# A change to a kernel

A Trainium2 kernel in raw Bass. Each change is traced through the code before it is run; then its result is given, and at the end why.

## The inputs

From the reference program:

~~~python
kernel_name = 'mk_conv_preact_d2_conv_nhwc256_f8c1e7'
~~~

The reference program's inputs, by name, type and shape:

~~~text
x: float32 [1, 128, 256, 256]
L0_conv_ln_w: float32 [128, 256, 256]
L0_conv_ln_b: float32 [128, 256, 256]
L0_conv_wq: float32 [256, 128]
L0_conv_wk: float32 [256, 128]
L0_conv_wv: float32 [256, 128]
L0_conv_wb: float32 [4, 128]
L0_conv_wg_w: float32 [256, 128]
L0_conv_wg_b: float32 [256]
L0_conv_wrep_w: float32 [128, 256]
L0_conv_wrep_b: float32 [128]
L1_conv_nonbatched_bias: float32 [1, 8, 256, 256]
L1_conv_Wq: float32 [256, 256]
L1_conv_Wk: float32 [256, 256]
L1_conv_Wv: float32 [256, 256]
L1_conv_Wg: float32 [256, 256]
L1_conv_gating_bias: float32 [256]
L1_conv_Wo: float32 [256, 256]
L1_conv_bo: float32 [256]
~~~

## The kernel

This version passes the check below. Parts that the changes do not touch are left out, as marked.

~~~python
from contextlib import ExitStack
import concourse.bass as bass
from concourse import mybir
ALU = mybir.AluOpType
ACT = mybir.ActivationFunctionType
AX = mybir.AxisListType
F32 = mybir.dt.float32
F16 = mybir.dt.float16
P = 128
BANK = 512
BIG = 3.0e38
GROUPS = 32
EPS_NORM = 1e-5
def wait(eng, sem, value):
    if isinstance(value, int) and value <= 0:
        return
    eng.wait_ge(sem, value)
def each_row(eng, rows, blk, row):
    n = rows // blk
# ... lines 20 to 29 left out
def copied(eng, S, r, h, nh):
    mine = [n for n in range(nh) if (n in BY_DVE[nh]) == (h in BY_DVE[nh])]
    wait(eng, S["ptv" if h in BY_DVE[nh] else "pt"], r * len(mine) + mine.index(h) + 1)
def two_layers(nc, x, ln_w, ln_b, wq0, wk0, wv0, wg0, wb0, wg0_b, wrep, wrep_b,
               pair_bias1, wq1, wk1, wv1, wg1, wg1_b, wo1, bo1, ident, out):
    C, H, W = x.shape
    JT = W // P
    NH0 = wb0.shape[1]
    D0 = wq0.shape[1] // NH0
    NH1 = pair_bias1.shape[0]
    D1 = wq1.shape[1] // NH1
    D = W
    MT = wq0.shape[1] // P
    GS = W // GROUPS
    COUNT = float(C * H * GS)
    SCALE0 = float(D0) ** -0.5
    SCALE1 = float(D1) ** -0.5
    QR = 4
    CH = QR * W
    NCH = H // QR
    PR = 2
    PW = PR * W
    NP = H // PR
    NR1 = C
    BW = 32
    with ExitStack() as ctx:
        def sb(name, shape, dt=F32):
            return ctx.enter_context(nc.sbuf_tensor(name, shape, dt))
        def sem(name):
            return ctx.enter_context(nc.semaphore(name))
        ps = ctx.enter_context(nc.psum_tensor("ps", [P, 8, BANK], F32))
# ... lines 61 to 66 stand in the diff
        ones = sb("ones", [P, P])
        wq0_sb, wk0_sb = (sb(n, [P, MT * P]) for n in ("wq0_sb", "wk0_sb"))
        wb0_sb = sb("wb0_sb", [P, BW])
        gb0 = sb("gb0", [P, MT])
        gb1 = sb("gb1", [P, MT])
        rb0 = sb("rb0", [P, 1])
        split0 = {n: sb(f"{n}0_parts", [P, 2, MT * P], F16) for n in "qkvg"}
        split1 = {n: sb(f"{n}1_parts", [P, 2, MT, D], F16) for n in "qkvg"}
        wrep_sb = sb("wrep_sb", [P, MT, C])
        wo1_parts = sb("wo1_parts", [P, 2, MT, D], F16)
        bo1_sb = sb("bo1_sb", [P, JT, D])
        nbias0 = sb("nbias0", [P, NH0, JT, W])
        nbias1 = sb("nbias1", [P, NH1, JT, W])
        abuf = sb("abuf", [P, 3, 2, CH])
        ya, sq = (sb(n, [P, 2, CH]) for n in ("ya", "sq"))
        prod = sb("prod", [3 * BW, 2, CH])
        sum0 = sb("sum0", [P, 2, CH])
        bias_parts = nc.dram_tensor("bias_parts", [3, NH0, H, W], F32, kind="Internal").ap()
# ... lines 85 to 88 left out
        mean_r, rstd_r = sb("mean_r", [P, PR, W]), sb("rstd_r", [P, PR, W])
        parts_sb = abuf[:].rearrange("p a n (m t k) -> p a (n m) t k", t=JT, k=W)
        x_in, w_in, b_in, xln, xres, x1 = (
            sb(n, [P, 2, PW]) for n in ("x_in", "w_in", "b_in", "xln", "xres", "x1"))
        wq1_sb, wk1_sb, wv1_sb, wg1_sb = (buf[:, n].rearrange("p (t d) -> p t d", t=MT)
                                          for buf in (w_in, b_in) for n in range(2))
        wv0_sb, wg0_sb = (xln[:, 0, n * MT * P:(n + 1) * MT * P] for n in range(2))
        wo1_sb = xln[:, 1].rearrange("p (t d) -> p t d", t=MT)
# ... lines 97 to 99 left out
        qk_sb = sb("qk_sb", [P, 2, 4, MT, W], F16)
        HH0, HH1 = P // D0, P // D1
        stacked = sb("stacked", [P, 2, HH1, 2, MT, W], F16)
        stacked1 = stacked[:]
        th_sb = sb("th_sb", [P, 2, MT, W])
        v_sb = sb("v_sb", [P, 2, JT, MT * P])
        p_sb = sb("p_sb", [P, 4, JT, W])
        pT_sb = sb("pT_sb", [P, NH1, JT, W])
        nmax = sb("nmax", [P, 2, 2 * NH1])
        rsum = sb("rsum", [P, 2, 2 * NH1])
        rinv = sb("rinv", [P, 2 * NH1])
        rwide = sb("rwide", [P, JT, MT * P])
        gr_sb = sb("gr_sb", [P, MT, W])
        og_sb = sb("og_sb", [P, MT, W])
        og_parts = sb("og_parts", [P, 2, MT, W], F16)
        late = [pT_sb[:].rearrange("p (a n h) t k -> p a n (h t k)", a=2, n=2)[:, a] for a in range(2)]
        late.append(p_sb[:].rearrange("p (n h) t k -> p n (h t k)", n=2))
        xa, wa, ba = ([abuf[:, a, 0], abuf[:, a, 1], late[a][:, 0], late[a][:, 1]] for a in range(3))
        r_in, xn, r_b, y_sb = (buf[:, n].rearrange("p (b t d) -> p b t d", b=2, t=JT)
                               for buf in (ya, sq) for n in range(2))
        xnT = sb("xnT", [P, 2, MT, W], F16)
        x1_dram = nc.dram_tensor("x1_dram", [C, H, W], F32, kind="Internal").ap()
# ... lines 122 to 135 left out
        def layer_sems(n):
            names = ("s", "t", "av", "q", "k", "v", "g", "r", "out", "max", "exp", "qh", "qe", "kh", "ke", "ve", "ge",
                     "pt", "ptv", "den", "wide", "gr", "gate", "oh", "oe", "fin", "xh", "nstep", "ln", "sstep", "res", "xt", "xte", "seen")
            return {k: sem(f"l{n}_{k}") for k in names}
        S0, S1 = layer_sems(0), layer_sems(1)
        l1_stacked = [[sem(f"l1_stacked{par}_{hh}") for hh in range(P // D1)] for par in range(2)]
        c_loaded = [sem("c_loaded0"), sem("c_loaded1")]
        c_stored = [sem("c_stored0"), sem("c_stored1")]
# ... lines 144 to 152 left out
        x1_l = x1_dram.rearrange("b (t l) d -> b l t d", t=JT)
        out_l = out.rearrange("b (t l) d -> b l t d", t=JT)
        weight_loads = [
            (ident_sb[:], ident), (wq0_sb[:], wq0), (wk0_sb[:], wk0), (wv0_sb[:], wv0), (wg0_sb[:], wg0),
            (wrep_sb[:], wrep.rearrange("(t p) o -> p t o", p=P)),
            (gb0[:], wg0_b), (gb1[:], wg1_b), (rb0[:], wrep_b),
# ... lines 159 to 164 left out
        weight_loads += [(bo1_sb[:, t, :], bo1.partition_broadcast(P)) for t in range(JT)]
        weight_loads += [(nbias1[:, h], pair_bias1[h].rearrange("(t p) k -> p t k", p=P)) for h in range(NH1)]
# ... lines 167 to 171 left out
        def _(sp):
            sp.wait_ge(consts_set, 1)
            sp.dma_start(wb0_sb[:, 0:NH0], wb0).then_inc(wb0_in, 16)
            def load_chunk(n, k):
                wait(sp, a_mm, n - 3)
                sp.sem_inc(sp_seen, 1)
                wait(sp, a_sum, n * 2 - 4)
# ... lines 179 to 181 left out
            def store_products(n, par):
                wait(sp, a_out, n + 1)
                for a in range(3):
                    sp.dma_start(parts_c[n, a], prod[a * BW:a * BW + NH0, par]).then_inc(a_stored[par], 16)
# ... lines 186 to 207 left out
            for a in range(3):
                for t in range(JT):
# ... lines 210 to 212 left out
            def load_pair(p, par):
                wait(sp, S0["res"], p - 1)
# ... lines 215 to 217 left out
            def store_pair(p, par):
                wait(sp, S0["fin"], p * 2 + 2)
                sp.dma_start(x1_p[p], x1[:, par]).then_inc(c_stored[par], 16)
            def row0(b, k, prv, cur, nxt):
                r = b * 4 + k
                if cur and k % 2 == 0 and not (isinstance(b, int) and b * 2 + k // 2 + 2 >= NP):
                    load_pair(b * 2 + k // 2 + 2, k // 2)
                if prv and cur and k % 2 == 1 and not (isinstance(b, int) and b * 2 + k // 2 < 1):
# ... lines 226 to 231 left out
            for par in range(2):
                sp.wait_ge(c_stored[par], 16 * (NP // 2))
            def load_row(r, par):
                wait(sp, S1["res"], r - 1)
                sp.dma_start(r_in[:, par], x1_l[r]).then_inc(e_loaded[par], 16)
            def store_row(r, par):
                wait(sp, S1["fin"], r + 1)
                sp.dma_start(out_l[r], y_sb[:, par]).then_inc(e_stored[par], 16)
            def row1(b, k, prv, cur, nxt):
# ... lines 241 to 243 left out
                if cur and not (isinstance(r, int) and r + 2 >= NR1):
                    load_row(r + 2, k)
                if nxt:
                    par = (k + 1) % 2
                    sp.wait_ge(S1["ke"], r + 2)
                    for hh in range(HH1):
                        for n in range(HH1):
                            q, k_ = n // 2, 2 + n % 2
                            sp.dma_start(stacked1[n * D1:(n + 1) * D1, par, hh],
                                         qk_sb[hh * D1:(hh + 1) * D1, par, q:k_ + 1:k_ - q]
                                         ).then_inc(l1_stacked[par][hh], 16)
# ... lines 255 to 261 left out
        def _(pool):
# ... lines 263 to 266 left out
            nc.gpsimd.tensor_scalar(nbias1[:], nbias1[:], -1.0, 0.0, ALU.mult, ALU.add).then_inc(setup_done, 1)
            nc.gpsimd.tensor_scalar(gb0[:], gb0[:], 0.5, 0.0, ALU.mult, ALU.add).then_inc(setup_done, 1)
            nc.gpsimd.tensor_scalar(gb1[:], gb1[:], 0.5, 0.0, ALU.mult, ALU.add).then_inc(setup_done, 1)
            nc.gpsimd.tensor_scalar(wv0_sb[:], wv0_sb[:], 0.5, 0.0, ALU.mult, ALU.add).then_inc(split_step, 1)
            nc.gpsimd.tensor_scalar(wv1_sb[:], wv1_sb[:], 0.5, 0.0, ALU.mult, ALU.add).then_inc(split_step, 1)
            pool.wait_ge(split_step, 2)
            whole = [(wq0_sb, split0["q"]), (wk0_sb, split0["k"]), (wv0_sb, split0["v"]), (wg0_sb, split0["g"]),
                     (wq1_sb, split1["q"]), (wk1_sb, split1["k"]), (wv1_sb, split1["v"]), (wg1_sb, split1["g"]),
                     (wo1_sb, wo1_parts)]
            for w, parts in whole:
                nc.gpsimd.tensor_scalar(parts[:, 0], w[:], 1.0, 0.0, ALU.mult, ALU.add).then_inc(split_step, 1)
            pool.wait_ge(split_step, 2 + len(whole))
            for w, parts in whole:
                last = nc.gpsimd.tensor_tensor(parts[:, 1], w[:], parts[:, 0], ALU.subtract)
            last.then_inc(setup_done, 1)
            mean, rstd = mean_r[:].rearrange("p r j -> p (r j)"), rstd_r[:].rearrange("p r j -> p (r j)")
            def norm_pair(i, par):
                p = i * 2 + par
                pool.wait_ge(c_loaded[par], i * 48 + 48)
                wait(pool, S0["v"], p * 2 - 2)
# ... lines 287 to 292 left out
                nc.gpsimd.tensor_tensor(xln[:, par], xln[:, par], b_in[:, par], ALU.add).then_inc(S0["nstep"], 1)
                pool.wait_ge(S0["nstep"], p * 5 + 4)
                pool.sem_inc(S0["seen"], 1)
                nc.gpsimd.tensor_scalar(xparts[:, par, 0], xln[:, par], 1.0, 0.0, ALU.mult, ALU.add
                                        ).then_inc(S0["nstep"], 1)
                pool.wait_ge(S0["nstep"], p * 5 + 5)
                nc.gpsimd.tensor_tensor(xparts[:, par, 1], xln[:, par], xparts[:, par, 0], ALU.subtract
                                        ).then_inc(S0["ln"], 1)
            def sum_pair(i, par):
                p = i * 2 + par
                wait(pool, S0["fin"], p * 2 + 2)
                wait(pool, S0["sstep"], p * 3)
                nc.gpsimd.tensor_tensor(sqr[:], x1[:, par], x1[:, par], ALU.mult).then_inc(S0["sstep"], 1)
                nc.gpsimd.tensor_tensor(sum1[:, 0], sum1[:, 0], x1[:, par], ALU.add).then_inc(S0["sstep"], 1)
                pool.wait_ge(S0["sstep"], p * 3 + 1)
                nc.gpsimd.tensor_tensor(sum1[:, 1], sum1[:, 1], sqr[:], ALU.add).then_inc(S0["sstep"], 1)
            def residual_pair(i, par):
                p = i * 2 + par
                wait(pool, S0["fin"], p * 2 - 2)
                pool.sem_inc(S0["seen"], 1)
                nc.gpsimd.tensor_scalar(xres[:, par], x_in[:, par], 1.0, rb0[:, 0:1], ALU.mult, ALU.add
                                        ).then_inc(S0["res"], 1)
# ... lines 315 to 325 left out
            mean1 = mean_r[:, 0:1, :].to_broadcast([P, JT, D])
            rstd1 = rstd_r[:, 0:1, :].to_broadcast([P, JT, D])
            def norm_row(i, par):
                r = i * 2 + par
                pool.wait_ge(e_loaded[par], i * 16 + 16)
                wait(pool, S1["xt"], r - 1)
                nc.gpsimd.tensor_tensor(xn[:, par], r_in[:, par], mean1, ALU.subtract).then_inc(S1["nstep"], 1)
                pool.wait_ge(S1["nstep"], r + 1)
                nc.gpsimd.tensor_tensor(xn[:, par], xn[:, par], rstd1, ALU.mult).then_inc(S1["ln"], 1)
            def residual_row(r, par):
                wait(pool, S1["fin"], r - 1)
                nc.gpsimd.tensor_tensor(r_b[:, par], r_in[:, par], bo1_sb[:], ALU.add).then_inc(S1["res"], 1)
            def split_outputs(r):
                wait(pool, S1["gate"], r + 1)
                pool.sem_inc(S1["seen"], 1)
                nc.gpsimd.tensor_scalar(og_parts[:, 0], og_sb[:], 1.0, 0.0, ALU.mult, ALU.add).then_inc(S1["oh"], 1)
                pool.wait_ge(S1["oh"], r + 1)
                nc.gpsimd.tensor_tensor(og_parts[:, 1], og_sb[:], og_parts[:, 0], ALU.subtract).then_inc(S1["oe"], 1)
# ... lines 344 to 362 left out
        def _(pe):
            mm = nc.tensor.matmul
            PARTS = ((0, 0), (0, 1), (1, 0))
            def products(i, k):
                n, par = i * 4 + k, k % 2
                wait(pe, a_out, n - 1)
                pe.wait_ge(a_loaded[k], i * 48 + 48)
                pe.wait_ge(a_prod, n + 1)
                for half in range(CH // BANK):
                    cols = slice(half * BANK, (half + 1) * BANK)
                    for a, src in enumerate((ya[:, par], wa[k], ba[k])):
                        last = mm(psA[par][a * BW:(a + 1) * BW, half, :], wb0_sb[:], src[:, cols],
                                  start=True, stop=True)
                last.then_inc(a_mm, 1)
            pe.wait_ge(wb0_in, 16)
            for k in range(4):
                products(0, k)
            with pe.Fori(1, NCH // 4) as i:
                for k in range(4):
                    products(i, k)
            def totals(k):
                pe.wait_ge(st_red, 2 * k + 2)
                mm(ps[:, 4, 0:2 * GROUPS], ones[:], gsum[:].rearrange("p s g -> p (s g)"),
                   start=True, stop=True).then_inc(st_mm, 1)
            pe.wait_ge(consts_set, CONSTS)
            totals(0)
            pe.wait_ge(weights_in, WEIGHTS)
# ... lines 390 to 404 stand in the diff
                g = r * NH1 + h
                m, hh = h % MT, h // MT
                if m == 0:
                    pe.wait_ge(l1_stacked[par][hh], nth * (16 * HH1))
                wait(pe, S1["exp"], g * 2 - 2)
                for t in range(JT):
# ... lines 411 to 416 stand in the diff
                for t in range(JT):
                    for u in range(JT):
                        last = nc.tensor.transpose(psT[h % 2][:, u, t * P:(t + 1) * P],
                                                   p_sb[:, h % 4, t, u * P:(u + 1) * P], ident_sb[:])
                last.then_inc(S["t"], 1)
            def weigh_values(S, r, half, nh, d, par):
                first, end = half * nh // 2, (half + 1) * nh // 2
                for n in range(first, end):
                    if not any((n in BY_DVE[nh]) == (m in BY_DVE[nh]) for m in range(n + 1, end)):
                        copied(pe, S, r, n, nh)
                if half == 0:
                    pe.wait_ge(S["ve"], r + 1)
                    wait(pe, S["gate"], r)
                for u in range(JT):
                    for h in range(first, end):
                        m, lo = h * d // P, h * d % P
                        last = mm(psO[lo:lo + d, m, :], v_sb[:, par, u, h * d:(h + 1) * d], pT_sb[:, h, u, :],
                                  start=(u == 0), stop=(u == JT - 1), skip_group_check=True)
                last.then_inc(S["av"], 1)
            def turn_sums(S, r, bank):
# ... lines 437 to 443 stand in the diff
                r = b * 4 + k
                k1 = (k + 1) % 4
                xr = [xparts[:, k1 // 2, a, (k1 % 2) * W:(k1 % 2 + 1) * W] for a in range(2)]
# ... lines 447 to 491 stand in the diff
                r = b * 2 + k
                par = (k + 1) % 2
                def project(bank, w):
                    for m in range(MT):
                        for c in range(MT):
                            for n, (a, e) in enumerate(PARTS):
                                last = mm(psJ[bank][:, m, :], w[:, a, c, m * P:(m + 1) * P], xnT[:, e, c, :],
                                          start=(c + n == 0), stop=(c == MT - 1 and n == 2))
                    return last
                for h in range(NH1):
                    if nxt and h == 0:
                        pe.wait_ge(S1["ln"], r + 2)
                        wait(pe, S1["ge"], r + 1)
                        for m in range(MT):
                            for t in range(JT):
                                last = nc.tensor.transpose(psJ[0][:, m, t * P:(t + 1) * P],
                                                           xn[:, par, t, m * P:(m + 1) * P], ident_sb[:])
                        last.then_inc(S1["xt"], 1)
                    if cur:
                        scores1(r, h, k % 2, b + 1)
                    if cur and h >= 2:
                        turn_probs(S1, r, h - 2, NH1)
                    if prv and h < 2:
                        turn_probs(S1, r - 1, h + 6, NH1)
                    if prv and h == 0:
                        weigh_values(S1, r - 1, 0, NH1, D1, (k - 1) % 2)
                    if nxt and h == 1:
                        pe.wait_ge(S1["xte"], r + 2)
                        wait(pe, S1["ve"], r + 1)
                        project(1, split1["q"]).then_inc(S1["q"], 1)
                    if nxt and h == 2:
# ... lines 523 to 529 stand in the diff
                        for t in range(JT):
                            for c in range(MT):
                                for n, (a, e) in enumerate(PARTS):
                                    last = mm(psJ[1][:, t, :], xnT[:, a, c, t * P:(t + 1) * P],
                                              split1["v"][:, e, c, :],
                                              start=(c + n == 0), stop=(c == MT - 1 and n == 2))
                        last.then_inc(S1["v"], 1)
                    if nxt and h == 5:
                        pe.wait_ge(S1["ke"], r + 2)
                        project(0, split1["g"]).then_inc(S1["g"], 1)
                    if prv and h >= 6:
                        pe.wait_ge(S1["oe"], r)
                        t = h - 6
                        for m in range(MT):
                            for n, (a, c) in enumerate(PARTS):
                                last = mm(psJ[2][:, t, :], og_parts[:, a, m, t * P:(t + 1) * P],
                                          wo1_parts[:, c, m, :],
                                          start=(m + n == 0), stop=(m == MT - 1 and n == 2))
                        if t == JT - 1:
                            last.then_inc(S1["out"], 1)
# ... lines 550 to 552 left out
        def _(act):
            def chunk(i, k):
                n, par = i * 4 + k, k % 2
                act.wait_ge(a_loaded[k], i * 48 + 48)
                wait(act, a_sum, n * 2)
                nc.scalar.activation(sq[:, par], xa[k], ACT.Square).then_inc(a_sq, 1)
                act.wait_ge(a_mm, n + 1)
                wait(act, a_stored[par], (i * 2 + k // 2) * 48)
                nc.scalar.activation(prod[:, par].rearrange("p (h n) -> p h n", n=BANK), psA[par],
                                     ACT.Copy).then_inc(a_out, 1)
            for k in range(4):
                chunk(0, k)
            with act.Fori(1, NCH // 4) as i:
                for k in range(4):
                    chunk(i, k)
            def sqrt_of(col, n, count):
                act.wait_ge(st_var, count)
                nc.scalar.activation(st[:, col, 0:n], st[:, col - 1, 0:n], ACT.Sqrt).then_inc(st_sqrt, 1)
            sqrt_of(1, GROUPS, 1)
            sqrt_of(5, 1, 2)
            act.wait_ge(setup_done, SETUP_OPS)
            def exponentials(S, r, h, nh, par):
                act.wait_ge(S["max"], r * nh + h + 1)
                for t in range(JT):
# ... lines 577 to 582 stand in the diff
            def gates(S, r, bank, par, half_bias):
# ... lines 584 to 608 stand in the diff
                r = b * 2 + k
                par = (k + 1) % 2
                for h in range(NH1):
                    if nxt and h == 0:
                        act.wait_ge(S1["xt"], r + 2)
                        nc.scalar.activation(xnT[:, 0], psJ[0], ACT.Copy).then_inc(S1["xh"], 1)
                    if nxt and h == 2:
                        for hh in range(HH1):
                            wait(act, l1_stacked[par][hh], (b + k) * (16 * HH1))
                        act.wait_ge(S1["q"], r + 2)
                        nc.scalar.activation(qk_sb[:, par, 0], psJ[1], ACT.Copy, scale=-SCALE1).then_inc(S1["qh"], 1)
                    if nxt and h == 3:
                        act.wait_ge(S1["k"], r + 2)
                        nc.scalar.activation(qk_sb[:, par, 2], psJ[0], ACT.Copy).then_inc(S1["kh"], 1)
# ... lines 623 to 629 stand in the diff
        @block.vector
        def _(dve):
            nc.vector.memset(sum0[:], 0.0).then_inc(a_sum, 2)
            def chunk(i, k):
                n, par = i * 4 + k, k % 2
                dve.wait_ge(a_loaded[k], i * 48 + 48)
                wait(dve, a_mm, n - 1)
                nc.vector.tensor_tensor(ya[:, par], xa[k], wa[k], ALU.mult).then_inc(a_prod, 1)
                dve.wait_ge(a_sum, n * 2 + 2)
                nc.vector.tensor_tensor(sum0[:, 0], sum0[:, 0], xa[k], ALU.add).then_inc(a_sum, 1)
                dve.wait_ge(a_sq, n + 1)
                nc.vector.tensor_tensor(sum0[:, 1], sum0[:, 1], sq[:, par], ALU.add).then_inc(a_sum, 1)
            for k in range(4):
                chunk(0, k)
            with dve.Fori(1, NCH // 4) as i:
# ... lines 645 to 653 left out
            def inverse_root(col, n, to):
# ... lines 655 to 658 left out
                then(v.tensor_scalar(t, t, -0.5, 1.5, ALU.mult, ALU.add))
                then(v.tensor_tensor(to, to, t, ALU.mult))
            def group_stats(sums, rows, k):
                for s in range(2):
                    v.tensor_reduce(gsum[:, s, :], sums[:, s, :].rearrange("p (r g e) -> p g r e", r=rows, e=GS),
                                    AX.XY, ALU.add).then_inc(st_red, 1)
                dve.wait_ge(st_mm, k + 1)
                then(v.tensor_scalar(st[:, 6:8, :], ps[:, 4, 0:2 * GROUPS].rearrange("p (s g) -> p s g", s=2),
# ... lines 667 to 672 left out
            v.tensor_scalar(var, st[:, 3, :], EPS_NORM, None, ALU.add).then_inc(st_var, 1)
            dve.wait_ge(st_var, 1)
            dve.wait_ge(st_sqrt, 1)
            gr = gtot[:, 0, :]
            inverse_root(0, GROUPS, gr)
            then(v.tensor_tensor(st[:, 2, :], gr, gr, ALU.mult))
            then(v.tensor_tensor(st[:, 2, :], st[:, 2, :], st[:, 3, :], ALU.mult))
            then(v.tensor_reduce(tall[:, 0:1], st[:, 2, :], AX.X, ALU.add))
            v.tensor_scalar(st[:, 4, 0:1], tall[:, 0:1], 1.0 / GROUPS, EPS_NORM, ALU.mult, ALU.add
# ... lines 682 to 688 left out
            then(v.tensor_scalar(tall[:, 2:3], tall[:, 2:3], -0.5, 1.5, ALU.mult, ALU.add))
            then(v.tensor_tensor(inverse_root_1, inverse_root_1, tall[:, 2:3], ALU.mult))
            then(v.tensor_scalar(gr, gr, inverse_root_1, None, ALU.mult))
            def spread(r):
                for dst, src in ((mean_r, mean), (rstd_r, gr)):
                    then(v.tensor_copy(dst[:, r, :].rearrange("p (g e) -> p g e", e=GS),
                                       src.unsqueeze(2).to_broadcast([P, GROUPS, GS])))
            for r in range(PR):
                spread(r)
            dve.wait_ge(parts_in, 16 * 3 * JT)
            parts = [parts_sb[:, a].rearrange("p h t k -> p (h t) k") for a in range(3)]
            wide = [P, NH0 * JT, W]
            then(v.tensor_tensor(parts[1], parts[1], mean_r[:, 0:1, :].to_broadcast(wide), ALU.mult))
            then(v.tensor_tensor(parts[0], parts[0], parts[1], ALU.subtract))
            then(v.tensor_tensor(parts[0], parts[0], rstd_r[:, 0:1, :].to_broadcast(wide), ALU.mult))
            flat = [parts_sb[:, a].rearrange("p h t k -> p (h t k)") for a in (0, 2)]
            v.scalar_tensor_tensor(out=nbias0[:].rearrange("p h t k -> p (h t k)"), in0=flat[0], scalar=-1.0,
                                   in1=flat[1], op0=ALU.mult, op1=ALU.subtract).then_inc(bias_ready, 1)
            dve.wait_ge(bias_ready, 1)
# ... lines 708 to 718 stand in the diff
                dve.wait_ge(S["exp"], (r + 1) * nh * 2)
                v.reciprocal(rinv[:, 0:nh * JT], rsum[:, par, 0:nh * JT]).then_inc(S["den"], 1)
                dve.wait_ge(S["den"], r + 1)
                v.tensor_copy(rwide[:].rearrange("p t (h e) -> p t h e", h=nh),
                              rinv[:, 0:nh * JT].rearrange("p (h t) -> p t h", t=JT).unsqueeze(3)
                              .to_broadcast([P, JT, nh, MT * P // nh])).then_inc(S["wide"], 1)
            def gates_over_sums(S, r, bank, par):
                dve.wait_ge(S["r"], r + 1)
# ... lines 727 to 741 stand in the diff
                                       scalar=scale, in1=high.rearrange("p m j -> p (m j)"),
                                       op0=ALU.mult, op1=ALU.subtract).then_inc(sem_low, 1)
# ... lines 744 to 775 stand in the diff
            v.tensor_scalar(var, st[:, 3, :], EPS_NORM, None, ALU.add).then_inc(st_var, 1)
            dve.wait_ge(st_var, 3)
            dve.wait_ge(st_sqrt, 3)
            inverse_root(0, GROUPS, gr)
            spread(0)
            v.tensor_copy(tall[:, 3:4], gr[:, 0:1]).then_inc(stats_ready[1], 1)
            def row1(b, k, prv, cur, nxt):
                r = b * 2 + k
# ... lines 784 to 792 stand in the diff
                        dve.wait_ge(S1["t"], r * NH1 + h - 1)
                        v.tensor_copy(pT_sb[:, (h - 2) % NH1], psT[h % 2]).then_inc(S1["ptv"], 1)
                    if prv and h == 1:
                        invert_sums(S1, r - 1, NH1, par)
                    if nxt and h == 2:
                        low_part(qk_sb[:, par, 1], qk_sb[:, par, 0], psJ[1], -SCALE1, S1["qh"], S1["qe"], r + 2)
# ... lines 799 to 807 stand in the diff
                        wait(dve, e_stored[par], (b - (k == 0)) * 16)
                        v.tensor_tensor(y_sb[:, par], psJ[2], r_b[:, par], ALU.add).then_inc(S1["fin"], 1)
            each_row(dve, NR1, 2, row1)
def kernel(**inputs):
    import numpy as _np
    import concourse.bacc as _bacc
    from concourse import mybir as _mybir
    from concourse.bass_utils import run_bass_kernel_spmd as _run
    def a(name):
        return _np.asarray(inputs[name])
    def pairs_first(w):
        return w.reshape(w.shape[0], 4, 2, 32).transpose(0, 2, 1, 3).reshape(w.shape)
    C, H, W = a("x").shape[1:]
    nh0 = a("L0_conv_wb").shape[0]
    hc0 = a("L0_conv_wq").shape[0]
# ... lines 823 to 841 left out
    args.append(nc.dram_tensor("out_0_dram", (C, H, W), _mybir.dt.float32, kind="ExternalOutput").ap())
    two_layers(nc, *args)
    r = _run(nc, [arrays], core_ids=[0])
    return r.results[0]["out_0_dram"].reshape(1, C, H, W)
~~~

## The check

Each version is built for the chip and then run in the instruction-level simulator with its race detector on. The run must end, and the outputs must be finite and agree with the reference within bounds. A version can fail by a data race, a semaphore race, a deadlock, NaN or inf, wrong values, a read of memory that it has not written, or a refusal by the build. The simulator fills memory that was never written with NaN and refuses most reads of bytes that still belong to an earlier tile.

## Change 1, to the kernel above

~~~diff
--- before.py
+++ after.py
@@ -61,6 +61,9 @@
         psS = [ps[:, b, :].rearrange("p (t k) -> p t k", t=JT) for b in (0, 1)]
         psT = [ps[:, b, :].rearrange("p (t j) -> p t j", t=JT) for b in (2, 3)]
         psJ = [ps[:, b, :].rearrange("p (t j) -> p t j", t=2) for b in (4, 5, 6)]
+        psS0 = [ps[:, b, :].rearrange("p (t k) -> p t k", t=JT) for b in range(4)]
+        psT0 = ps[:, 4, :].rearrange("p (t j) -> p t j", t=JT)
+        psJ0 = [ps[:, b, :].rearrange("p (t j) -> p t j", t=2) for b in (5, 6)]
         psO = ps[:, 7, :].rearrange("p (m j) -> p m j", m=2)
         psA = [ps[0:3 * BW, b:b + 2, :] for b in (0, 2)]
         ident_sb = sb("ident_sb", [P, P])
@@ -390,15 +393,12 @@
             pe.wait_ge(setup_done, SETUP_OPS)
             pe.wait_ge(bias_ready, 1)
             def scores0(r, m, par):
-                if m == 0:
-                    pe.wait_ge(S0["qe"], r + 1)
-                    pe.wait_ge(S0["ke"], r + 1)
-                wait(pe, S0["exp"], (r * NH0 + m * HH0) * 2)
+                wait(pe, S0["exp"], (r * NH0 - NH0 + m * HH0 + HH0) * 2)
                 for t in range(JT):
                     for n, (a, c) in enumerate(PARTS):
                         for hh in range(HH0):
                             rows = slice(hh * D0, (hh + 1) * D0)
-                            last = mm(psS[hh][:, t, :], qk_sb[rows, par, a, m, t * P:(t + 1) * P],
+                            last = mm(psS0[m * HH0 + hh][:, t, :], qk_sb[rows, par, a, m, t * P:(t + 1) * P],
                                       qk_sb[rows, par, 2 + c, m, :], start=(n == 0), stop=(n == 2))
                 last.then_inc(S0["s"], HH0)
             def scores1(r, h, par, nth):
@@ -411,6 +411,25 @@
                     last = mm(psS[h % 2][:, t, :], stacked1[:, par, hh, 0, m, t * P:(t + 1) * P],
                               stacked1[:, par, hh, 1, m, :], start=True, stop=True)
                 last.then_inc(S1["s"], 1)
+            def turn_probs0(r, h):
+                pe.wait_ge(S0["exp"], (r * NH0 + h) * 2 + 2)
+                wait(pe, S0["pt"], r * NH0 + h)
+                for t in range(JT):
+                    for u in range(JT):
+                        last = nc.tensor.transpose(psT0[:, u, t * P:(t + 1) * P],
+                                                   p_sb[:, h, t, u * P:(u + 1) * P], ident_sb[:])
+                last.then_inc(S0["t"], 1)
+            def weigh_values0(r, par):
+                pe.wait_ge(S0["pt"], (r + 1) * NH0)
+                pe.wait_ge(S0["ve"], r + 1)
+                wait(pe, S0["gate"], r)
+                for m in range(MT):
+                    for u in range(JT):
+                        for hh in range(HH0):
+                            h, lo = m * HH0 + hh, hh * D0
+                            last = mm(psO[lo:lo + D0, m, :], v_sb[:, par, u, h * D0:(h + 1) * D0], pT_sb[:, h, u, :],
+                                      start=(u == 0), stop=(u == JT - 1), skip_group_check=True)
+                last.then_inc(S0["av"], 1)
             def turn_probs(S, r, h, nh):
                 pe.wait_ge(S["exp"], (r * nh + h) * 2 + 2)
                 copied(pe, S, r if h >= 2 else r - 1, (h - 2) % nh, nh)
@@ -437,7 +456,7 @@
                 pe.wait_ge(S["wide"], r + 1)
                 for m in range(MT):
                     for t in range(JT):
-                        last = nc.tensor.transpose(psJ[bank][:, m, t * P:(t + 1) * P],
+                        last = nc.tensor.transpose(bank[:, m, t * P:(t + 1) * P],
                                                    rwide[:, t, m * P:(m + 1) * P], ident_sb[:])
                 last.then_inc(S["r"], 1)
             def row0(b, k, prv, cur, nxt):
@@ -447,45 +466,59 @@
                 def project(bank, w):
                     for m in range(MT):
                         for n, (a, c) in enumerate(PARTS):
-                            last = mm(psJ[bank][:, m, :], w[:, a, m * P:(m + 1) * P], xr[c],
+                            last = mm(psJ0[bank][:, m, :], w[:, a, m * P:(m + 1) * P], xr[c],
                                       start=(n == 0), stop=(n == 2))
                     return last
-                for h in range(NH0):
-                    if nxt and h == 0:
-                        if k1 % 2 == 0:
-                            pe.wait_ge(S0["ln"], (b + (k == 3)) * 2 + k1 // 2 + 1)
-                        wait(pe, S0["ge"], r + 1)
-                        project(0, split0["q"]).then_inc(S0["q"], 1)
-                        wait(pe, S0["ve"], r + 1)
-                        project(1, split0["k"]).then_inc(S0["k"], 1)
-                    if cur and h % HH0 == 0:
-                        scores0(r, h // HH0, k % 2)
-                    if cur and h >= 2:
-                        turn_probs(S0, r, h - 2, NH0)
-                    if prv and h < 2:
-                        turn_probs(S0, r - 1, h + 2, NH0)
-                    if prv and h == 1:
-                        weigh_values(S0, r - 1, 0, NH0, D0, (k - 1) % 2)
-                        wait(pe, S0["fin"], r - 1)
-                        turn_sums(S0, r - 1, 2)
-                    if prv and h == 2:
-                        weigh_values(S0, r - 1, 1, NH0, D0, (k - 1) % 2)
-                    if nxt and h == 2:
-                        pe.wait_ge(S0["qe"], r + 2)
-                        project(0, split0["g"]).then_inc(S0["g"], 1)
-                    if nxt and h == 3:
+                if cur:
+                    pe.wait_ge(S0["qe"], r + 1)
+                    pe.wait_ge(S0["ke"], r + 1)
+                    scores0(r, 0, k % 2)
+                if prv:
+                    turn_probs0(r - 1, 2)
+                if nxt:
+                    if k1 % 2 == 0:
+                        pe.wait_ge(S0["ln"], (b + (k == 3)) * 2 + k1 // 2 + 1)
+                    wait(pe, S0["ge"], r + 1)
+                    project(0, split0["q"]).then_inc(S0["q"], 1)
+                if prv:
+                    turn_probs0(r - 1, 3)
+                if nxt:
+                    wait(pe, S0["ve"], r + 1)
+                    wait(pe, S0["fin"], r - 1)
+                    project(1, split0["k"]).then_inc(S0["k"], 1)
+                if cur:
+                    scores0(r, 1, k % 2)
+                if prv:
+                    weigh_values0(r - 1, (k - 1) % 2)
+                    if nxt:
                         pe.wait_ge(S0["ke"], r + 2)
-                        for t in range(JT):
-                            for n, (a, c) in enumerate(PARTS):
-                                last = mm(psJ[1][:, t, :], xr[a][:, t * P:(t + 1) * P], split0["v"][:, c, :],
-                                          start=(n == 0), stop=(n == 2))
-                        last.then_inc(S0["v"], 1)
-                    if prv and h == 3:
-                        pe.wait_ge(S0["gate"], r)
-                        for m in range(MT):
-                            last = mm(psJ[2][:, 0, :], wrep_sb[:, m, :], og_sb[:, m, :],
-                                      start=(m == 0), stop=(m == MT - 1))
-                        last.then_inc(S0["out"], 1)
+                    elif cur:
+                        pe.wait_ge(S0["ve"], r + 1)
+                    wait(pe, S0["fin"], r - 1)
+                    turn_sums(S0, r - 1, psJ0[1])
+                if cur:
+                    turn_probs0(r, 0)
+                if nxt:
+                    pe.wait_ge(S0["qe"], r + 2)
+                    project(0, split0["g"]).then_inc(S0["g"], 1)
+                    pe.wait_ge(S0["ke"], r + 2)
+                    if prv:
+                        pe.wait_ge(S0["gr"], r)
+                    for t in range(JT):
+                        for n, (a, c) in enumerate(PARTS):
+                            last = mm(psJ0[1][:, t, :], xr[a][:, t * P:(t + 1) * P], split0["v"][:, c, :],
+                                      start=(n == 0), stop=(n == 2))
+                    last.then_inc(S0["v"], 1)
+                if cur:
+                    turn_probs0(r, 1)
+                if prv:
+                    pe.wait_ge(S0["gate"], r)
+                    if nxt:
+                        pe.wait_ge(S0["ve"], r + 2)
+                    for m in range(MT):
+                        last = mm(psJ0[1][:, 0, :], wrep_sb[:, m, :], og_sb[:, m, :],
+                                  start=(m == 0), stop=(m == MT - 1))
+                    last.then_inc(S0["out"], 1)
             each_row(pe, H, 4, row0)
             totals(1)
             def row1(b, k, prv, cur, nxt):
@@ -523,7 +556,7 @@
                         project(0, split1["k"]).then_inc(S1["k"], 1)
                     if prv and h == 3:
                         wait(pe, S1["fin"], r - 1)
-                        turn_sums(S1, r - 1, 2)
+                        turn_sums(S1, r - 1, psJ[2])
                         weigh_values(S1, r - 1, 1, NH1, D1, (k - 1) % 2)
                     if nxt and h == 4:
                         pe.wait_ge(S1["qe"], r + 2)
@@ -577,6 +610,17 @@
                     nc.scalar.activation(p_sb[:, h % 4, t, :], psS[h % 2][:, t, :], ACT.Exp,
                                          bias=nmax[:, par, 2 * h + t:2 * h + t + 1], scale=-1.0,
                                          accum_out=rsum[:, par, 2 * h + t:2 * h + t + 1]).then_inc(S["exp"], 1)
+            def exponentials0(r, h, par):
+                act.wait_ge(S0["max"], r * NH0 + h + 1)
+                wait(act, S0["t"], r * NH0 + h - 3)
+                for t in range(JT):
+                    nc.scalar.activation(p_sb[:, h, t, :], psS0[h][:, t, :], ACT.Exp,
+                                         bias=nmax[:, par, 2 * h + t:2 * h + t + 1], scale=-1.0,
+                                         accum_out=rsum[:, par, 2 * h + t:2 * h + t + 1]).then_inc(S0["exp"], 1)
+            def copy_turned0(r, h):
+                act.wait_ge(S0["t"], r * NH0 + h + 1)
+                wait(act, S0["av"], r)
+                nc.scalar.activation(pT_sb[:, h], psT0, ACT.Copy).then_inc(S0["pt"], 1)
             def copy_turned(S, g, h):
                 act.wait_ge(S["t"], g + 1)
                 nc.scalar.activation(pT_sb[:, h], psT[h % 2], ACT.Copy).then_inc(S["pt"], 1)
@@ -584,25 +628,35 @@
                 act.wait_ge(S["g"], r + 1)
                 wait(act, S["gr"], r - 1)
                 for m in range(MT):
-                    last = nc.scalar.activation(th_sb[:, par, m, :], psJ[bank][:, m, :], ACT.Tanh,
+                    last = nc.scalar.activation(th_sb[:, par, m, :], bank[:, m, :], ACT.Tanh,
                                                 bias=half_bias[:, m:m + 1], scale=0.5)
                 last.then_inc(S["ge"], 1)
             def row0(b, k, prv, cur, nxt):
                 r = b * 4 + k
                 par = (k + 1) % 2
-                for h in range(NH0):
-                    if nxt and h == 0:
-                        act.wait_ge(S0["q"], r + 2)
-                        wait(act, S0["s"], r * NH0)
-                        nc.scalar.activation(qk_sb[:, par, 0], psJ[0], ACT.Copy, scale=-SCALE0).then_inc(S0["qh"], 1)
-                        act.wait_ge(S0["k"], r + 2)
-                        nc.scalar.activation(qk_sb[:, par, 2], psJ[1], ACT.Copy).then_inc(S0["kh"], 1)
-                    if nxt and h == 3:
-                        gates(S0, r + 1, 0, par, gb0)
-                    if (cur and h >= 2) or (prv and h < 2):
-                        copy_turned(S0, r * NH0 + h - 2, (h - 2) % NH0)
-                    if cur:
-                        exponentials(S0, r, h, NH0, k % 2)
+                if prv:
+                    copy_turned0(r - 1, 2)
+                if cur:
+                    exponentials0(r, 0, k % 2)
+                if prv:
+                    copy_turned0(r - 1, 3)
+                if nxt:
+                    act.wait_ge(S0["q"], r + 2)
+                    wait(act, S0["s"], r * NH0)
+                    nc.scalar.activation(qk_sb[:, par, 0], psJ0[0], ACT.Copy, scale=-SCALE0).then_inc(S0["qh"], 1)
+                if cur:
+                    exponentials0(r, 1, k % 2)
+                if nxt:
+                    act.wait_ge(S0["k"], r + 2)
+                    nc.scalar.activation(qk_sb[:, par, 2], psJ0[1], ACT.Copy).then_inc(S0["kh"], 1)
+                if cur:
+                    exponentials0(r, 2, k % 2)
+                    exponentials0(r, 3, k % 2)
+                    copy_turned0(r, 0)
+                if nxt:
+                    gates(S0, r + 1, psJ0[0], par, gb0)
+                if cur:
+                    copy_turned0(r, 1)
             each_row(act, H, 4, row0)
             sqrt_of(1, GROUPS, 3)
             def row1(b, k, prv, cur, nxt):
@@ -623,7 +677,7 @@
                     if (cur and 2 <= h < 6) or (prv and h == 1):
                         copy_turned(S1, r * NH1 + h - 2, (h - 2) % NH1)
                     if nxt and h == 6:
-                        gates(S1, r + 1, 0, par, gb1)
+                        gates(S1, r + 1, psJ[0], par, gb1)
                     if cur:
                         exponentials(S1, r, h, NH1, k % 2)
             each_row(act, NR1, 2, row1)
@@ -708,11 +762,11 @@
             v.tensor_copy(tall[:, 3:4], tall[:, 1:2]).then_inc(stats_ready[0], 1)
             dve.wait_ge(setup_done, SETUP_OPS)
             dve.wait_ge(consts_set, CONSTS)
-            def bias_and_max(S, r, h, nh, par, nbias):
+            def bias_and_max(S, r, h, nh, par, nbias, bank):
                 dve.wait_ge(S["s"], r * nh + h + 1)
                 dve.sem_inc(S["seen"], 1)
                 for t in range(JT):
-                    last = v.tensor_tensor_reduce(psS[h % 2][:, t, :], psS[h % 2][:, t, :], nbias[:, h, t, :], 1.0, BIG,
+                    last = v.tensor_tensor_reduce(bank[:, t, :], bank[:, t, :], nbias[:, h, t, :], 1.0, BIG,
                                            ALU.add, ALU.min, nmax[:, par, 2 * h + t:2 * h + t + 1])
                 last.then_inc(S["max"], 1)
             def invert_sums(S, r, nh, par):
@@ -727,15 +781,16 @@
                 dve.wait_ge(S["ge"], r + 1)
                 v.scalar_tensor_tensor(out=gr_sb[:].rearrange("p m j -> p (m j)"),
                                        in0=th_sb[:, par].rearrange("p m j -> p (m j)"), scalar=1.0,
-                                       in1=psJ[bank].rearrange("p m j -> p (m j)"),
+                                       in1=bank.rearrange("p m j -> p (m j)"),
                                        op0=ALU.add, op1=ALU.mult).then_inc(S["gr"], 1)
-            def gate_outputs(S, r):
-                dve.wait_ge(S["av"], (r + 1) * 2)
+            def gate_outputs(S, r, blocks):
+                dve.wait_ge(S["av"], (r + 1) * blocks)
+                wait(dve, S["out"], r)
                 dve.wait_ge(S["gr"], r + 1)
                 v.tensor_tensor(og_sb[:], psO, gr_sb[:], ALU.mult).then_inc(S["gate"], 1)
             def copy_values(S, r, bank, par):
                 dve.wait_ge(S["v"], r + 1)
-                v.tensor_copy(v_sb[:, par], psJ[bank]).then_inc(S["ve"], 1)
+                v.tensor_copy(v_sb[:, par], bank).then_inc(S["ve"], 1)
             def low_part(dst, high, src, scale, done, sem_low, count):
                 dve.wait_ge(done, count)
                 v.scalar_tensor_tensor(out=dst.rearrange("p m j -> p (m j)"), in0=src.rearrange("p m j -> p (m j)"),
@@ -744,32 +799,35 @@
             def row0(b, k, prv, cur, nxt):
                 r = b * 4 + k
                 par = (k + 1) % 2
-                for h in range(NH0):
-                    if nxt and h == 0:
-                        low_part(qk_sb[:, par, 1], qk_sb[:, par, 0], psJ[0], -SCALE0, S0["qh"], S0["qe"], r + 2)
-                    if prv and h == 3:
-                        gate_outputs(S0, r - 1)
-                    if cur:
-                        bias_and_max(S0, r, h, NH0, k % 2, nbias0)
-                    if prv and h == 0:
-                        invert_sums(S0, r - 1, NH0, par)
-                    if nxt and h == 0:
-                        low_part(qk_sb[:, par, 3], qk_sb[:, par, 2], psJ[1], 1.0, S0["kh"], S0["ke"], r + 2)
-                    if prv and h == 2:
-                        gates_over_sums(S0, r - 1, 2, par)
-                    if nxt and h == 3:
-                        copy_values(S0, r + 1, 1, par)
-                    if prv and h == 3:
-                        kp = (k - 1) % 4
-                        pair, half = kp // 2, kp % 2
-                        dve.wait_ge(S0["out"], r)
-                        if half == 0:
-                            i = b - (k == 0)
-                            dve.wait_ge(S0["res"], i * 2 + pair + 1)
-                            wait(dve, S0["sstep"], (i * 2 + pair - 1) * 3)
-                            wait(dve, c_stored[pair], i * 16)
-                        v.tensor_tensor(x1[:, pair, half * W:(half + 1) * W], psJ[2][:, 0, :],
-                                        xres[:, pair, half * W:(half + 1) * W], ALU.add).then_inc(S0["fin"], 1)
+                if cur:
+                    for h in range(2):
+                        bias_and_max(S0, r, h, NH0, k % 2, nbias0, psS0[h])
+                if prv:
+                    invert_sums(S0, r - 1, NH0, par)
+                if nxt:
+                    low_part(qk_sb[:, par, 1], qk_sb[:, par, 0], psJ0[0], -SCALE0, S0["qh"], S0["qe"], r + 2)
+                if cur:
+                    bias_and_max(S0, r, 2, NH0, k % 2, nbias0, psS0[2])
+                if nxt:
+                    low_part(qk_sb[:, par, 3], qk_sb[:, par, 2], psJ0[1], 1.0, S0["kh"], S0["ke"], r + 2)
+                if cur:
+                    bias_and_max(S0, r, 3, NH0, k % 2, nbias0, psS0[3])
+                if prv:
+                    gates_over_sums(S0, r - 1, psJ0[1], par)
+                    gate_outputs(S0, r - 1, 1)
+                if nxt:
+                    copy_values(S0, r + 1, psJ0[1], par)
+                if prv:
+                    kp = (k - 1) % 4
+                    pair, half = kp // 2, kp % 2
+                    dve.wait_ge(S0["out"], r)
+                    if half == 0:
+                        i = b - (k == 0)
+                        dve.wait_ge(S0["res"], i * 2 + pair + 1)
+                        wait(dve, S0["sstep"], (i * 2 + pair - 1) * 3)
+                        wait(dve, c_stored[pair], i * 16)
+                    v.tensor_tensor(x1[:, pair, half * W:(half + 1) * W], psJ0[1][:, 0, :],
+                                    xres[:, pair, half * W:(half + 1) * W], ALU.add).then_inc(S0["fin"], 1)
             each_row(dve, H, 4, row0)
             dve.wait_ge(S0["sstep"], NP * 3)
             group_stats(sum1, PR, 1)
@@ -784,9 +842,9 @@
                 par = (k + 1) % 2
                 for h in range(NH1):
                     if prv and h == 4:
-                        gate_outputs(S1, r - 1)
+                        gate_outputs(S1, r - 1, 2)
                     if cur:
-                        bias_and_max(S1, r, h, NH1, k % 2, nbias1)
+                        bias_and_max(S1, r, h, NH1, k % 2, nbias1, psS[h % 2])
                     if nxt and h == 0:
                         low_part(xnT[:, 1], xnT[:, 0], psJ[0], 1.0, S1["xh"], S1["xte"], r + 2)
                     if (cur and h >= 6) or (prv and h == 0):
@@ -799,9 +857,9 @@
                     if nxt and h == 3:
                         low_part(qk_sb[:, par, 3], qk_sb[:, par, 2], psJ[0], 1.0, S1["kh"], S1["ke"], r + 2)
                     if prv and h == 3:
-                        gates_over_sums(S1, r - 1, 2, par)
+                        gates_over_sums(S1, r - 1, psJ[2], par)
                     if nxt and h == 5:
-                        copy_values(S1, r + 1, 1, par)
+                        copy_values(S1, r + 1, psJ[1], par)
                     if prv and h == 7:
                         dve.wait_ge(S1["out"], r)
                         dve.wait_ge(S1["res"], r)
~~~

### Trace

1. Diff by hunk.
- Names: `psS0` is banks 0-3, `psT0` bank 4, `psJ0` banks 5 and 6; `psO` stays bank 7.
- PE `scores0`: waits moved out, new `exp` count, writes `psS0`.
- PE: new `turn_probs0` (bank 4, `t`) and `weigh_values0` (bank 7, one `av` per row).
- `turn_sums` takes an AP as bank.
- PE `row0`: reordered; `psJ0[1]` now serves k, the turned sums, v and the output.
- Layer 1 `turn_sums` gets `psJ[2]`.
- ACT: new `exponentials0` and `copy_turned0`; `gates` takes an AP; `row0` reordered; layer 1 `gates` gets `psJ[0]`.
- DVE: `bias_and_max`, `gates_over_sums` and `copy_values` take APs; `gate_outputs` takes `blocks` and a new `out` wait; `row0` reordered; layer 1 calls adapted.

2. Sizes. The old code indexed `psS[hh]`, two banks, and `h + 2` up to 3, which gives HH0=2, NH0=4, D0=64, MT=2, JT=2. Then `psS0[m * HH0 + hh]` spans 0..3. Counts per row: `s` 4, `exp` 8, `t` 4, `pt` 4, `av` 1. `each_row` is left out; its use shows step r doing next=r+1, cur=r, prv=r-1.

3. Banks 0-3. `wait(pe, S0["exp"], (r * NH0 - NH0 + m * HH0 + HH0) * 2)`. Row 0: -4 and 0, both skipped. Row 5, m=0: (20-4+2)*2=36, the exponentials of row 4 heads 0 and 1. m=1: 40, all of row 4. So each pair of banks has been read before it is rewritten. DVE waits `s` at r*4+h+1, ACT waits `max` at the same count. Could PE row tiles collide? hh=0 and hh=1 are different row tiles, which the Trainium skill's PSUM page forbids in one bank at once; they write separate banks. Each t group finishes before the next start in its bank.

4. Bank 4. `turn_probs0(r,h)` waits `pt` at r*4+h, so the previous ACT copy has read it. `totals(0)` also writes bank 4 and DVE reads it; `turn_probs0(0,0)` waits `exp`, behind `max`, behind DVE code that follows the statistics. `totals(1)` waits `st_red` 4, behind every `fin`, hence behind every `pt`. Ordered both ways.

5. Bank 5. q of row r+1 waits `ge` r+1, meaning the tanh of row r has read g. ACT copies (`qh`), DVE's low part reads (`qe` r+2), then g is projected after `qe` r+2. The chain has no gap.

6. Bank 6, the most reused, at step 5. k of row 6: waits `ve` 6 (v of row 5 copied) and `fin` 4 (output of row 3 consumed); that output was the last write, at step 4. Turned sums of row 4: wait `ke` 7, which follows `kh`, so both readers of k are done. v of row 6: `pe.wait_ge(S0["gr"], r)` = 5, so `gates_over_sums(4)` has read. Output of row 4: `gate` 5 and `ve` 7. DVE's addition gives `fin` 5; step 6 waits `fin` 5 before k. First trips: at step -1, k then v after `ke` 1; at step 0 k waits `ve` 1, and no prv. Last: at r=H-1 no nxt, `elif cur` waits `ve` H and `fin` H-2; at r=H `fin` H-1 precedes the sums. Every reader is waited for.

7. Bank 7. For each m, u=0 starts hh=0 and hh=1 on disjoint column tiles, then u=1 adds; m=1 clears bits only after m=0 is complete. Clearing bits leaves data, by the PSUM page, so the product survives. `wait(pe, S0["gate"], r)` with r-1 protects the DVE read.

8. SBUF slots. `p_sb[:, h]`: ACT waits `t` at r*4+h-3, the transpose of row r-1 head h. `pT_sb[:, h]`: `wait(act, S0["av"], r)` holds row r until row r-1 was weighed; weighing waits `pt` r*4 for all four heads. `v_sb`: row r+1 shares a slot with row r-1, and `copy_values` follows `gate_outputs`, which waits `av` r. `qk_sb`: ACT waits `s` r*4, all scores of row r-1. `og_sb`: `wait(dve, S["out"], r)` now covers the read by the previous output matmul. `th_sb`: `gr` as before. `nmax`: bias of row r needs `s`, behind `exp` past row r-2. `rsum`: DVE waited `den` for row r-2 one step earlier. `rwide`: rewritten after `gates_over_sums` waited `r` a step earlier.

9. Can the new order block? Step 5, simulated. PE scores heads 0 and 1 need only step 4 results. DVE bias 0 and 1 run; `invert_sums(4)` needs `exp` 40, past. PE turns head 2 of row 4 (`pt` 18, end of ACT's step 4). ACT copies it, does exp head 0, copies head 3 once PE has projected q and turned head 3. ACT then makes `qh`, DVE `qe`; ACT's exp head 1 needs only DVE's earlier bias. PE projects k, then scores heads 2 and 3 with `exp` 40. ACT `kh`; DVE bias 2 then `ke` then bias 3. ACT exp 2 and 3. PE weighs, turns sums after `ke` 7, turns head 0 after exp 0.

10. Remainder of that step: ACT copies head 0 with `av` 5, PE projects g, then waits `gr` 5: DVE needs bias 3, `r` and `ge` 5, all available. PE does v, turns head 1, waits `gate` and `ve` 7; DVE copies v before waiting `out`. No cycle appears. Pool's `norm_pair` waits `v` p*2-2: v is still the last use of `xparts` for a row, after q, k and g. Pool's row loop is left out; `fin` is still waited before v of row r+1, as previously, so no new dependence on it is formed.

11. Last and first steps. At r=-1 ACT waits `q` 1, `k` 1, then `g` 1; PE gives g after `qe` 1. At r=H only prv code runs: heads 2 and 3, weigh, sums, output; ACT copies both, DVE finishes. Values match.

12. Layer 1. `av` still 2 per row and `blocks` is 2. `out` for row r-2 is issued at PE step r-1, h=7, so the added wait is met. All calls pass APs of the same banks: `psJ[0]`, `psJ[1]`, `psJ[2]`, `psS[h % 2]`. Its first PSUM writes wait `S1["ln"]`, behind the statistics, which follow all of layer 0's `fin`.

13. Legality. PSUM operands are fp32, written by PE or DVE, read by ACT or DVE; `scalar_tensor_tensor` and `tensor_tensor` have one PSUM input. No new SBUF allocation. `wait` skips nonpositive integers, as at row 0.

14. No fault was found. The riskiest access is bank 6 with four writes per step; `wait(pe, S0["fin"], r - 1)` before k, with `gr` and `ve` later, closes it. The unseen row driver and Pool loop leave some doubt; the forecast is a pass.

Verdict before the run: it passes the check (chance of passing: 88 in 100).

### Result

The version passed the check. It also gave the right result on a Trainium2 chip.

## Why change 1 passed

A near version failed with a data race:

~~~text
PsumBankConflict: PSUM bank conflict (core 0): PE WRITE(ps) and the earlier DVE READ(ps) both use PSUM bank 6, partitions 0-31, and nothing orders them: the earlier instruction is DVE instruction #227 and engine PE is only synchronized with DVE instructions through #226.
Prior Instruction I-4651 : DVE TensorCopy wait:S[l0_v]>=1 out=[dt.float32@v_sb_set:[[1024, 128], [1, 512]]] in=[dt.float32@ps_set+3072:[[4096, 128], [1, 512]]]  update:S[l0_ve]++1
[cut]
~~~

From that version to this one:

~~~diff
--- before.py
+++ after.py
@@ -484,4 +484,5 @@
                     turn_probs0(r - 1, 3)
                 if nxt:
+                    wait(pe, S0["ve"], r + 1)
                     wait(pe, S0["fin"], r - 1)
                     project(1, split0["k"]).then_inc(S0["k"], 1)
~~~

Bank 6 was the easiest to break. As `psJ0[1]` it carries k, the turned sums, v and the output projection in one row step, where the old code kept the sums and output in `psJ[2]`. DVE reads v out of it in `copy_values`, its last bank 6 read in a step without `prv`. PE's next write there is k of the following row, and `wait(pe, S0["ve"], r + 1)` makes it follow that copy.

The near version lacks exactly this line. Its message names the DVE TensorCopy that waits `l0_v` at 1 and updates `l0_ve`: the v copy of row 0. PE was ordered only through DVE #226, likely the low part that raises `ke`; the copy is #227. The PE write is likely k of row 1 at step 0, where `wait(pe, S0["fin"], r - 1)` has a negative count.

By the code, step 1 is open as well, since step 0 issues no output (not run as a separate failure). From step 2 on, the preceding step's `pe.wait_ge(S0["ve"], r + 2)`, before the output matmul, already covers the copy.

The rule comes from the message and the Trainium skill's PSUM page: two engines' accesses to one bank and quadrant must be ordered. This version also gave the right result on the chip.

The trace in hindsight. The forecast was right. Step 6 decided it: it followed all four bank 6 writes, put `ve` 6 before k of row 6, and at step 0 stated "k waits `ve` 1", the count whose absence failed the near version. Step 14 named bank 6 as the riskiest access but quoted the `fin` wait as the closing line, with `gr` and `ve` after it; the near version has all of those waits and still raced, so that sentence of step 14 is false: the `ve` wait before k, which step 6 counted, is needed too. Steps 2 and 10 rested partly on the left-out `each_row` and Pool row loop. The pass settles those doubts for this shape in the simulator, and the chip run gave the right result.

To carry over. When a change makes several matmul results share one PSUM bank, check for each write that PE waits for the bank's last reader, with separate trips for the first steps, where waits belonging to a previous row are skipped or not issued.
